# A change to a kernel

A Trainium2 kernel in Tile for eight cores. Each change is traced through the code before it is run; then its result is given, and at the end why.

## The inputs

From the reference program:

~~~python
kernel_name = 'mk_xattn_ffn_d2_seqx_r4_5739fa'
~~~

The reference program's inputs, by name, type and shape, before any split over the cores:

~~~text
x: bfloat16 [32, 128, 256]
ctx_1024: bfloat16 [32, 128, 256]
mask_BxSxS2_ff1: bfloat16 [32, 128, 128]
L0_xattn_Wq: bfloat16 [256, 256]
L0_xattn_bq: bfloat16 [256]
L0_xattn_Wk: bfloat16 [256, 256]
L0_xattn_bk: bfloat16 [256]
L0_xattn_Wv: bfloat16 [256, 256]
L0_xattn_bv: bfloat16 [256]
L0_ffn_w1: bfloat16 [1024, 256]
L0_ffn_b1: bfloat16 [1024]
L0_ffn_w2: bfloat16 [256, 1024]
L0_ffn_b2: bfloat16 [256]
L1_xattn_Wq: bfloat16 [256, 256]
L1_xattn_bq: bfloat16 [256]
L1_xattn_Wk: bfloat16 [256, 256]
L1_xattn_bk: bfloat16 [256]
L1_xattn_Wv: bfloat16 [256, 256]
L1_xattn_bv: bfloat16 [256]
L1_xattn_Wo: bfloat16 [256, 256]
L1_xattn_bo: bfloat16 [256]
L1_ffn_router_w: bfloat16 [8, 256]
L1_ffn_router_b: bfloat16 [8]
L1_ffn_experts_inter: bfloat16 [8, 256, 1024]
L1_ffn_experts_out: bfloat16 [8, 1024, 256]
~~~

## The kernel

This version passes the check below. Lines that stand in the diff are not repeated here, as marked.

~~~python
# ... lines 1 to 9 stand in the diff
ALU = mybir.AluOpType
# ... lines 11 to 208 stand in the diff
                if l == 0:
# ... lines 210 to 215 stand in the diff
                for (q0, qn, slot) in segs:
# ... lines 217 to 287 stand in the diff
        wsum = sb([64, 1], F32, "wsum")
        nc.scalar.activation(we[:], pl[0:64, 0:8], ACT.Exp, bias=nmx[:], accum_out=wsum[:])
        nc.vector.reciprocal(wsum[:], wsum[:])
        wd = sb([64, 8, 64], BF16, "wd")
        nc.vector.tensor_scalar(we[:], we[:], wsum[:], None, ALU.mult)
        nc.vector.tensor_tensor(wd[:], we[:].unsqueeze(2).to_broadcast([64, 8, 64]), ident[0:64, 0:64].unsqueeze(1).to_broadcast([64, 8, 64]), ALU.mult)
        pw = ps_m.tile([128, 8, 64], F32, name="pm", tag="pm")
        nc.tensor.matmul(pw[:], ones[0:64, :], wd[:], start=True, stop=True)
# ... lines 296 to 316 stand in the diff
        pt = ps_t.tile([64, 2, 128], BF16, name="pt", tag="pt")
        for d in range(2):
# ... lines 319 to 333 stand in the diff
~~~

## The check

Each version is built for the chip and then run in the instruction-level simulator with its race detector on. The run must end, and the outputs must be finite and agree with the reference within bounds. A version can fail by a data race, a semaphore race, a deadlock, NaN or inf, wrong values, a read of memory that it has not written, or a refusal by the build. The simulator fills memory that was never written with NaN and refuses most reads of bytes that still belong to an earlier tile. Tile gives a tile its slot at its first write; tiles of one tag take their slots in the order in which the code first writes them, while other ready work may be reordered; a deadlock over slots is found when the kernel is built.

## Change 1, to the kernel above

~~~diff
--- before.py
+++ after.py
@@ -1,9 +1,8 @@
+from contextlib import ExitStack
+import ml_dtypes
 import numpy as np
-import ml_dtypes
 import concourse.bass as bass
-import concourse.tile as tile
 from concourse import mybir
-from concourse.kernels.custom_comms.mesh import tile_mesh_allgather_device
 F32 = mybir.dt.float32
 BF16 = mybir.dt.bfloat16
 ACT = mybir.ActivationFunctionType
@@ -11,198 +10,201 @@
 AX = mybir.AxisListType
 GROUPS = [list(range(8))]
 CSC = 10000.0 / 8192.0
+ALLC = ("core_a", "core_b", "hbm")
 def input_shard_spec():
-    return {}
+    s = {k: (ALLC, None) for k in ("L0_ffn_w1", "L0_ffn_w2")}
+    s.update({"L1_xattn_" + k: (ALLC, None) for k in ("Wq", "Wk", "Wv", "Wo")})
+    return s
 def kernel(tc, ins, outs):
     nc = tc.nc
     out = outs[0]
-    ident_d = nc.inline_tensor(np.eye(128).astype(ml_dtypes.bfloat16), name="ident_c")
-    par = ((np.arange(128) // 16) % 2)
+    par = (np.arange(128) // 16) % 2
     msk = np.stack([par == 0, par == 1], 1).astype(np.float32)
     msk_d = nc.inline_tensor(np.concatenate([msk * 0.25 / CSC, msk], 1).astype(np.float32), name="parity_c")
-    pid = nc.sync.partition_id()
-    j = nc.sync.snap(pid // 2)
-    odd = nc.sync.snap(pid % 2)
-    M0 = nc.sync.snap(pid * 64)
-    H0 = nc.sync.snap(j * 896 + odd * 64 + 896)
-    F0 = nc.sync.snap(j * 896 + odd * 512 + 512)
     x2 = ins["x"][:, :, :].rearrange("b s d -> (b s) d")
     c2 = ins["ctx_1024"][:, :, :].rearrange("b s d -> (b s) d")
     m2 = ins["mask_BxSxS2_ff1"][:, :, :].rearrange("b s d -> (b s) d")
-    from contextlib import ExitStack
     with ExitStack() as es:
         P = es.enter_context(tc.sbuf_pool(name="main", bufs=1))
-        W2 = es.enter_context(tc.sbuf_pool(name="work", bufs=2))
-        PT = es.enter_context(tc.sbuf_pool(name="pt", bufs=2))
+        WK = es.enter_context(tc.sbuf_pool(name="work", bufs=2))
+        PT = es.enter_context(tc.sbuf_pool(name="pt", bufs=3))
         ps_s = es.enter_context(tc.psum_pool(name="ps_s", bufs=2))
         ps_t = es.enter_context(tc.psum_pool(name="ps_t", bufs=2))
         ps_m = es.enter_context(tc.psum_pool(name="ps_m", bufs=2))
         def sb(shape, dt, name):
             return P.tile(shape, dt, name=name)
+        GW = sb([128, 8, 770], BF16, "GW")
+        SW = sb([128, 770], BF16, "SW")
+        OUT = sb([128, 4, 256], BF16, "OUT")
+        GA = sb([128, 8, 256], BF16, "GA")
+        GM = sb([128, 8, 256], BF16, "GM")
+        GB = sb([128, 8, 512], BF16, "GB")
+        cc = es.enter_context(tc.collective(replica_groups=GROUPS, shared_outs=[GW[:], GA[:], GM[:], GB[:]], sems=4))
         xb = sb([128, 4, 256], BF16, "xb")
         ctx = sb([128, 5, 256], BF16, "ctx")
         mk = sb([128, 4, 128], BF16, "mk")
         ident = sb([128, 128], BF16, "ident")
         msk4 = sb([128, 4], F32, "msk4")
-        nc.sync.dma_start(out=xb[0:64, 0, :], in_=x2[bass.ds(M0, 64), :])
-        nc.sync.dma_start(out=xb[64:128, 0, :], in_=x2[bass.ds(H0, 64), :])
-        nc.sync.dma_start(out=xb[:, 1:4, :], in_=x2[bass.ds(F0, 384), :].rearrange("(t p) d -> p t d", p=128))
-        nc.scalar.dma_start(out=ident[:], in_=ident_d[:, :])
-        nc.scalar.dma_start(out=msk4[:], in_=msk_d[:, :])
         wn = {}
-        def load_w(eng, key, oblk, cols):
-            t = sb([128, oblk, cols], BF16, "n_" + key)
+        def load_w(eng, key):
+            t = sb([128, 2, 256], BF16, "n_" + key)
             eng.dma_start(out=t[:], in_=ins[key][:, :].rearrange("(o p) c -> p o c", p=128))
             wn[key] = t
-        load_w(nc.scalar, "L0_xattn_Wq", 2, 256)
-        load_w(nc.scalar, "L0_xattn_Wk", 2, 256)
-        cj = nc.sync.snap(j * 128)
-        cH = nc.sync.snap(j * 896 + 896)
-        nc.sync.dma_start(out=ctx[:, 0, :], in_=c2[bass.ds(cj, 128), :])
-        nc.sync.dma_start(out=ctx[:, 1, :], in_=c2[bass.ds(cH, 128), :])
-        nc.sync.dma_start(out=ctx[:, 2:5, :], in_=c2[bass.ds(F0, 384), :].rearrange("(t p) d -> p t d", p=128))
-        load_w(nc.scalar, "L0_xattn_Wv", 2, 256)
-        nc.sync.dma_start(out=mk[0:64, 0, :], in_=m2[bass.ds(M0, 64), :])
-        nc.sync.dma_start(out=mk[64:128, 0, :], in_=m2[bass.ds(H0, 64), :])
-        nc.sync.dma_start(out=mk[:, 1:4, :], in_=m2[bass.ds(F0, 384), :].rearrange("(t p) d -> p t d", p=128))
-        brow = sb([16, 128], BF16, "brow")
-        for i, key in enumerate(["L0_xattn_bq", "L0_xattn_bk", "L1_xattn_bq", "L1_xattn_bk"]):
-            nc.gpsimd.dma_start(out=brow[2 * i:2 * i + 2, :], in_=ins[key][:].rearrange("(g p) -> g p", p=128))
-        nc.gpsimd.dma_start(out=brow[8:16, :], in_=ins["L0_ffn_b1"][:].rearrange("(g p) -> g p", p=128))
-        vrow = sb([1, 5, 256], BF16, "vrow")
-        for i, key in enumerate(["L0_xattn_bv", "L0_ffn_b2", "L1_xattn_bv", "L1_xattn_bo"]):
-            nc.gpsimd.dma_start(out=vrow[0:1, i, :], in_=ins[key][:].rearrange("(a p) -> a p", a=1))
-        nc.gpsimd.dma_start(out=vrow[0:1, 4, 0:8], in_=ins["L1_ffn_router_b"][:].rearrange("(a p) -> a p", a=1))
-        load_w(nc.sync, "L0_ffn_w1", 8, 256)
-        load_w(nc.sync, "L0_ffn_w2", 2, 1024)
-        for k in ["Wk", "Wv", "Wq", "Wo"]:
-            load_w(nc.sync, "L1_xattn_" + k, 2, 256)
-        rwn = sb([8, 256], BF16, "rwn")
-        nc.sync.dma_start(out=rwn[:], in_=ins["L1_ffn_router_w"][:, :])
-        E1 = [sb([128, 2, 1024], BF16, f"e1_{e}") for e in range(8)]
-        E2 = [sb([128, 8, 256], BF16, f"e2_{e}") for e in range(8)]
-        for e in range(8):
-            nc.sync.dma_start(out=E1[e][:], in_=ins["L1_ffn_experts_inter"][e, :, :].rearrange("(k p) i -> p k i", p=128))
-            nc.sync.dma_start(out=E2[e][:], in_=ins["L1_ffn_experts_out"][e, :, :].rearrange("(k p) i -> p k i", p=128))
+        load_w(nc.scalar, "L0_xattn_Wq")
+        load_w(nc.scalar, "L0_xattn_Wk")
+        def regs(eng):
+            pid = eng.partition_id()
+            j = eng.snap(pid // 2)
+            odd = eng.snap(pid % 2)
+            return dict(M0=eng.snap(pid * 64), H0=eng.snap(j * 896 + odd * 64 + 896), F0=eng.snap(j * 896 + odd * 512 + 512),
+                        cj=eng.snap(j * 128), cH=eng.snap(j * 896 + 896))
+        rs_ = regs(nc.sync)
+        ra_ = rs_
+        def ld3(eng, dst, src):
+            return eng.dma_start(out=dst, in_=src.rearrange("(t p) d -> p t d", p=128))
+        nc.sync.dma_start(out=xb[0:64, 0, :], in_=x2[bass.ds(rs_["M0"], 64), :])
+        nc.sync.dma_start(out=xb[64:128, 0, :], in_=x2[bass.ds(rs_["H0"], 64), :])
+        ld3(nc.sync, xb[:, 1:4, :], x2[bass.ds(rs_["F0"], 384), :])
+        nc.sync.dma_start(out=ctx[:, 0, :], in_=c2[bass.ds(ra_["cj"], 128), :])
+        nc.sync.dma_start(out=ctx[:, 1, :], in_=c2[bass.ds(ra_["cH"], 128), :])
+        ld3(nc.sync, ctx[:, 2:5, :], c2[bass.ds(ra_["F0"], 384), :])
+        load_w(nc.scalar, "L0_xattn_Wv")
+        w1n = sb([128, 256], BF16, "w1n")
+        nc.scalar.dma_start(out=w1n[:], in_=ins["L0_ffn_w1"][:, :])
+        w2n = sb([32, 1024], BF16, "w2n")
+        nc.scalar.dma_start(out=w2n[:], in_=ins["L0_ffn_w2"][:, :])
+        w4n = sb([128, 256], BF16, "w4n")
+        for i, k in enumerate(["Wq", "Wk", "Wv", "Wo"]):
+            nc.scalar.dma_start(out=w4n[32 * i:32 * i + 32, :], in_=ins["L1_xattn_" + k][:, :])
+        nc.sync.dma_start(out=mk[0:64, 0, :], in_=m2[bass.ds(rs_["M0"], 64), :])
+        nc.sync.dma_start(out=mk[64:128, 0, :], in_=m2[bass.ds(rs_["H0"], 64), :])
+        ld3(nc.sync, mk[:, 1:4, :], m2[bass.ds(rs_["F0"], 384), :])
         ones = sb([128, 128], BF16, "ones")
-        nc.gpsimd.memset(ones[:], 1.0)
+        ones5 = sb([128, 512], BF16, "ones5")
+        vrow = sb([128, 9, 256], BF16, "vrow")
+        nc.vector.memset(ones[:], 1.0)
+        nc.vector.memset(vrow[:], 0.0)
+        nc.vector.memset(ones5[:], 1.0)
         b10k = sb([128, 1], F32, "b10k")
-        nc.gpsimd.memset(b10k[:], -10000.0)
+        nc.vector.memset(b10k[:], -10000.0)
         mhalf = sb([128, 4], F32, "mhalf")
-        nc.gpsimd.memset(mhalf[:], -0.5)
+        nc.vector.memset(mhalf[:], -0.5)
         V = [sb([128, 5, 16, 17], BF16, f"V{l}") for l in range(2)]
         for l in range(2):
-            nc.gpsimd.memset(V[l][:, :, :, 16:17], 1.0)
+            nc.vector.memset(V[l][:, :, :, 16:17], 1.0)
+        nc.gpsimd.affine_select(out=ident[:], in_=ones[:], compare_op=ALU.is_equal, fill=0.0, base=0, pattern=[[-1, 128]], channel_multiplier=1)
+        nc.gpsimd.dma_start(out=msk4[:], in_=msk_d[:, :])
+        VR = {}
+        for i, key in enumerate(["L0_xattn_bq", "L0_xattn_bk", "L0_xattn_bv", "L0_ffn_b2", "L1_xattn_bk", "L1_xattn_bv", "L1_xattn_bq", "L1_xattn_bo"]):
+            nc.gpsimd.dma_start(out=vrow[0:1, i, :], in_=ins[key][:].rearrange("(a p) -> a p", a=1))
+            VR[key] = i
+        nc.gpsimd.dma_start(out=vrow[0:1, 8, 0:8], in_=ins["L1_ffn_router_b"][:].rearrange("(a p) -> a p", a=1))
+        brow = sb([8, 128], BF16, "brow")
+        nc.gpsimd.dma_start(out=brow[:], in_=ins["L0_ffn_b1"][:].rearrange("(g p) -> g p", p=128))
+        rwn = sb([8, 256], BF16, "rwn")
+        nc.gpsimd.dma_start(out=rwn[:], in_=ins["L1_ffn_router_w"][:, :])
         id8k = sb([128, 4, 128], BF16, "id8k")
+        nc.vector.tensor_scalar(id8k[:], ident[:].unsqueeze(1).to_broadcast([128, 4, 128]), 8192.0, None, ALU.mult)
         def ev(eng, out_, in_):
             if eng is nc.scalar:
                 nc.scalar.copy(out_, in_)
             else:
                 eng.tensor_copy(out_, in_)
-        def transp_w(src, oblk, eng, name, func=None):
-            C = src.shape[2]
-            cb = C // 128
-            dst = sb([128, cb, oblk * 128], BF16, name)
-            if cb == 2:
-                for o0 in range(0, oblk, 4):
-                    n = min(4, oblk - o0)
-                    pt = ps_t.tile([128, cb, n * 128], BF16, name="pt", tag="pt")
-                    for o in range(n):
-                        for c in range(cb):
-                            nc.tensor.transpose(pt[:, c, o * 128:(o + 1) * 128], src[:, o0 + o, c * 128:(c + 1) * 128], ident[:])
-                    d = dst[:, :, o0 * 128:(o0 + n) * 128]
-                    if func is not None:
-                        nc.scalar.activation(d, pt[:], func)
-                    else:
-                        ev(eng, d, pt[:])
-            else:
-                for c0 in range(0, cb, 4):
-                    pt = ps_t.tile([128, 4, oblk * 128], BF16, name="pt", tag="pt")
-                    for c in range(4):
-                        for o in range(oblk):
-                            nc.tensor.transpose(pt[:, c, o * 128:(o + 1) * 128], src[:, o, (c0 + c) * 128:(c0 + c + 1) * 128], ident[:])
-                    ev(eng, dst[:, c0:c0 + 4, :], pt[:])
+        def transp_w(src, eng, name):
+            dst = sb([128, 2, 256], BF16, name)
+            pt = ps_t.tile([128, 2, 256], BF16, name="pt", tag="pt")
+            for o in range(2):
+                for c in range(2):
+                    nc.tensor.transpose(pt[:, c, o * 128:(o + 1) * 128], src[:, o, c * 128:(c + 1) * 128], ident[:])
+            ev(eng, dst[:], pt[:])
             return dst
-        def layernorm_T(X, name, tiles=(0, 1, 2, 3)):
-            st = W2.tile([128, 4, 6], F32, name="st", tag="st")
-            mv = W2.tile([128, 4, 2], F32, name="mv", tag="mv")
-            for t in tiles:
-                nc.vector.bn_stats(st[:, t, :], X[:, t, :])
-                nc.vector.bn_aggr(mv[:, t, :], st[:, t, :])
-            rs = W2.tile([128, 4], F32, name="rs", tag="rs")
-            ve = W2.tile([128, 4], F32, name="ve", tag="ve")
+        st = sb([128, 4, 4, 6], F32, "st")
+        mv = sb([128, 4, 4, 2], F32, "mv")
+        rs = sb([128, 4, 4], F32, "rs")
+        ve = sb([128, 4, 4], F32, "ve")
+        xnT = [sb([128, 2, 512], BF16, f"xnT{i}") for i in range(4)]
+        def ln_stats(k, X, t):
+            nc.vector.bn_stats(st[:, k, t, :], X[:, t, :])
+            nc.vector.bn_aggr(mv[:, k, t, :], st[:, k, t, :])
+        def ln_rest(k, X, tiles, eng):
             a, b = tiles[0], tiles[-1] + 1
-            nc.gpsimd.tensor_scalar(ve[:, a:b], mv[:, a:b, 1], 1e-5, None, ALU.add)
-            nc.gpsimd.tensor_tensor(rs[:, a:b], ve[:, a:b], mhalf[:, a:b], ALU.pow)
-            xn = W2.tile([128, 4, 256], BF16, name="xn", tag="xn")
-            xT = W2.tile([128, 2, 512], BF16, name="xT", tag="xT")
-            pt = ps_t.tile([128, 2, 512], BF16, name="pt", tag="pt")
-            for t in tiles:
-                nc.vector.tensor_scalar(xn[:, t, :], X[:, t, :], mv[:, t, 0:1], rs[:, t:t + 1], ALU.subtract, ALU.mult)
-                for c in range(2):
-                    nc.tensor.transpose(pt[:, c, t * 128:(t + 1) * 128], xn[:, t, c * 128:(c + 1) * 128], ident[:])
-            nc.scalar.copy(xT[:, :, a * 128:b * 128], pt[:, :, a * 128:b * 128])
-            return xT
-        pb = ps_t.tile([128, 16], BF16, name="pt", tag="pt")
-        nc.tensor.transpose(pb[:, 0:16], brow[0:16, :], ident[0:16, 0:16])
-        bcol = sb([128, 16], F32, "bcol")
-        nc.vector.tensor_copy(bcol[:], pb[:, 0:16])
-        for i in range(4):
-            nc.gpsimd.tensor_scalar(id8k[:, i, :], ident[:], 8192.0, None, ALU.mult)
-        wqT = [None, None]; wkT = [None, None]; wvT = [None, None]
-        wqT[0] = transp_w(wn["L0_xattn_Wq"], 2, nc.vector, "wq0T")
-        X = sb([128, 4, 256], F32, "X")
-        xT0 = layernorm_T(xb, "ln0")
-        wkT[0] = transp_w(wn["L0_xattn_Wk"], 2, nc.vector, "wk0T")
-        wvT[0] = transp_w(wn["L0_xattn_Wv"], 2, nc.vector, "wv0T")
+            nc.gpsimd.tensor_scalar(ve[:, k, a:b], mv[:, k, a:b, 1], 1e-5, None, ALU.add)
+            nc.gpsimd.tensor_tensor(rs[:, k, a:b], ve[:, k, a:b], mhalf[:, a:b], ALU.pow)
+            xn = WK.tile([128, 4, 256], BF16, name="xn", tag="xn")
+            pt = ps_t.tile([128, 2, len(tiles) * 128], BF16, name="pt", tag="pt")
+            for i, t in enumerate(tiles):
+                nc.vector.tensor_scalar(xn[:, t, :], X[:, t, :], mv[:, k, t, 0:1], rs[:, k, t:t + 1], ALU.subtract, ALU.mult)
+                for c in range(2):
+                    nc.tensor.transpose(pt[:, c, i * 128:(i + 1) * 128], xn[:, t, c * 128:(c + 1) * 128], ident[:])
+            ev(eng, xnT[k][:, :, a * 128:b * 128], pt[:])
+        wT0 = {}
+        def lhs_w(l, k, c, g):
+            if l == 0:
+                return wT0[k][:, c, g * 128:(g + 1) * 128]
+            return WQK[:, c, ("Wq", "Wk").index(k), 128 * g:128 * g + 128]
+        def rhs_w(l, k, c):
+            if l == 0:
+                return wT0[k][:, c, :]
+            m = "Wq Wk Wv Wo".split().index(k)
+            o = 512 + c * 128 + m * 32
+            return GW[:, :, o:o + 32]
+        al1 = sb([128, 8], F32, "al1")
+        WQK = sb([128, 2, 2, 256], BF16, "WQK")
         cT = sb([128, 2, 640], BF16, "cT")
-        for s0, n in ((0, 2), (2, 3)):
-            pt = ps_t.tile([128, 2, n * 128], BF16, name="pt", tag="pt")
-            for s in range(n):
-                for c in range(2):
-                    nc.tensor.transpose(pt[:, c, s * 128:(s + 1) * 128], ctx[:, s0 + s, c * 128:(c + 1) * 128], ident[:])
-            nc.scalar.copy(cT[:, :, s0 * 128:(s0 + n) * 128], pt[:])
         KT = [sb([128, 2, 640], BF16, f"KT{l}") for l in range(2)]
         Q = [[sb([128, 2, 512], BF16, f"Q{l}_{p}") for p in range(2)] for l in range(2)]
-        def make_q(l, xT):
+        def make_cT(slots, eng):
+            n = len(slots)
+            pt = ps_t.tile([128, 2, n * 128], BF16, name="pt", tag="pt")
+            for i, s in enumerate(slots):
+                for c in range(2):
+                    nc.tensor.transpose(pt[:, c, i * 128:(i + 1) * 128], ctx[:, s, c * 128:(c + 1) * 128], ident[:])
+            ev(eng, cT[:, :, slots[0] * 128:(slots[0] + n) * 128], pt[:])
+        def make_q(l, tiles):
+            n = len(tiles) * 128
+            a = tiles[0] * 128
+            pm = ps_m.tile([128, 2, n], F32, name="pm", tag="pm")
+            br = vrow[:, VR[f"L{l}_xattn_bq"], :]
+            for g in range(2):
+                for c in range(2):
+                    nc.tensor.matmul(pm[:, g, :], lhs_w(l, "Wq", c, g), xnT[2 * l][:, c, a:a + n], start=c == 0, stop=False)
+                nc.tensor.matmul(pm[:, g, :], br[:, g * 128:(g + 1) * 128], ones5[:, 0:n], start=False, stop=True)
+            nc.vector.tensor_scalar(Q[l][0][:, :, a:a + n], pm[:], msk4[:, 2 * l:2 * l + 1], None, ALU.mult)
+            nc.scalar.activation(Q[l][1][:, :, a:a + n], pm[:], ACT.Copy, scale=msk4[:, 2 * l + 1:2 * l + 2])
+        def make_k(l, slots, eng):
+            n = len(slots) * 128
+            a = slots[0] * 128
+            br = vrow[:, VR[f"L{l}_xattn_bk"], :]
             for g in range(2):
                 pm = ps_m.tile([128, 512], F32, name="pm", tag="pm")
                 for c in range(2):
-                    nc.tensor.matmul(pm[:], wqT[l][:, c, g * 128:(g + 1) * 128], xT[:, c, :], start=c == 0, stop=c == 1)
-                for p in range(2):
-                    mcol = msk4[:, (2 * l + p):(2 * l + p) + 1]
-                    nc.vector.tensor_scalar(Q[l][p][:, g, :], pm[:], bcol[:, 4 * l + g:4 * l + g + 1], mcol, ALU.add, ALU.mult)
-        def make_kv(l):
-            for g in range(2):
-                for s0, n in ((0, 256), (256, 384)):
-                    pm = ps_m.tile([128, 512], F32, name="pm", tag="pm")
-                    for c in range(2):
-                        nc.tensor.matmul(pm[:, 0:n], wkT[l][:, c, g * 128:(g + 1) * 128], cT[:, c, s0:s0 + n], start=c == 0, stop=c == 1)
-                    nc.scalar.activation(KT[l][:, g, s0:s0 + n], pm[:, 0:n], ACT.Identity, bias=bcol[:, 4 * l + 2 + g:4 * l + 3 + g])
-            for s0, n in ((0, 2), (2, 2), (4, 1)):
-                pm = ps_m.tile([128, 2, 256], F32, name="pm", tag="pm")
-                for s in range(n):
-                    for c in range(2):
-                        nc.tensor.matmul(pm[:, s, :], cT[:, c, (s0 + s) * 128:(s0 + s + 1) * 128], wvT[l][:, c, :], start=c == 0, stop=False)
-                    nc.tensor.matmul(pm[:, s, :], ones[0:1, :], vrow[0:1, 2 * l, :], start=False, stop=True)
-                nc.vector.tensor_copy(V[l][:, s0:s0 + n, :, 0:16], pm[:, 0:n, :].rearrange("p s (h d) -> p s h d", h=16))
-        den = [sb([128, 4, 16], F32, f"den{l}") for l in range(2)]
+                    nc.tensor.matmul(pm[:, 0:n], lhs_w(l, "Wk", c, g), cT[:, c, a:a + n], start=c == 0, stop=False)
+                nc.tensor.matmul(pm[:, 0:n], br[:, g * 128:(g + 1) * 128], ones5[:, 0:n], start=False, stop=True)
+                ev(eng, KT[l][:, g, a:a + n], pm[:, 0:n])
+        def make_v(l, slots, eng):
+            n = len(slots)
+            pm = ps_m.tile([128, 2, 256], F32, name="pm", tag="pm")
+            for i, s in enumerate(slots):
+                for c in range(2):
+                    nc.tensor.matmul(pm[:, i, :], cT[:, c, s * 128:(s + 1) * 128], rhs_w(l, "Wv", c), start=c == 0, stop=False)
+                nc.tensor.matmul(pm[:, i, :], ones[:], vrow[:, VR[f"L{l}_xattn_bv"], :], start=False, stop=True)
+            ev(eng, V[l][:, slots[0]:slots[0] + n, :, 0:16], pm[:, 0:n, :].rearrange("p s (h d) -> p s h d", h=16))
         rec = [sb([128, 4, 16], F32, f"rec{l}") for l in range(2)]
-        def attention(l, t, res_out):
+        def attn_scores(l, t):
             Pt = PT.tile([128, 4, 4, 128], BF16, name="Pt", tag="Pt")
             segs = ((0, 64, 0), (64, 64, 1)) if t == 0 else ((0, 128, t + 1),)
             for half in range(2):
                 S = ps_s.tile([128, 2, 4, 128], F32, name="S", tag="S")
-                for s2 in range(2):
-                    s = half * 2 + s2
-                    if l == 0:
+                if l == 0:
+                    for s2 in range(2):
                         nc.tensor.matmul(S[:, s2, :, :], mk[:, t, :], id8k[:], start=True, stop=False, skip_group_check=True)
-                    for g in range(2):
+                for g in range(2):
+                    for (q0, qn, slot) in segs:
                         for p in range(2):
-                            hs = g * 2 + p
-                            for (q0, qn, slot) in segs:
+                            for s2 in range(2):
+                                s = half * 2 + s2
                                 nc.tensor.matmul(
-                                    S[:, s2, hs, q0:q0 + qn],
+                                    S[:, s2, g * 2 + p, q0:q0 + qn],
                                     KT[l][32 * s:32 * s + 32, g, slot * 128:slot * 128 + 128],
                                     Q[l][p][32 * s:32 * s + 32, g, t * 128 + q0:t * 128 + q0 + qn],
                                     start=l == 1, stop=True, skip_group_check=True)
@@ -210,6 +212,8 @@
                     nc.scalar.activation(Pt[:, half * 2:half * 2 + 2, :, :], S[:], ACT.Exp, bias=b10k[:], scale=CSC)
                 else:
                     nc.scalar.activation(Pt[:, half * 2:half * 2 + 2, :, :], S[:], ACT.Exp, scale=0.25)
+            return Pt, segs
+        def attn_av(l, t, Pt, segs, res_out):
             O = ps_m.tile([128, 16, 17], F32, name="pm", tag="pm")
             for h in range(16):
                 s, p, g = (h % 8) // 2, h % 2, h // 8
@@ -217,71 +221,147 @@
                     nc.tensor.matmul(O[q0:q0 + qn, h, :], Pt[:, s, g * 2 + p, q0:q0 + qn], V[l][:, slot, h, :], start=True, stop=True, skip_group_check=True)
             nc.vector.reciprocal(rec[l][:, t, :], O[:, :, 16])
             nc.vector.tensor_tensor(res_out, O[:, :, 0:16], rec[l][:, t, :].unsqueeze(2).to_broadcast([128, 16, 16]), ALU.mult)
-        make_q(0, xT0)
-        make_kv(0)
-        for t in range(4):
-            tmp = W2.tile([128, 16, 16], F32, name="tmp", tag="tmp")
-            attention(0, t, tmp[:])
+        X = sb([128, 4, 256], F32, "X")
+        def attn0(t):
+            Pt, segs = attn_scores(0, t)
+            tmp = WK.tile([128, 16, 16], F32, name="tmp", tag="tmp")
+            attn_av(0, t, Pt, segs, tmp[:])
             nc.gpsimd.tensor_tensor(X[:, t, :], tmp[:].rearrange("p h d -> p (h d)"), xb[:, t, :], ALU.add)
-        al1 = sb([128, 8], F32, "al1")
-        nc.vector.tensor_reduce(al1[:], wn["L0_ffn_w1"][:], AX.X, ALU.add, apply_absolute_value=True)
-        nc.gpsimd.tensor_scalar(al1[:], al1[:], 1.0 / 256, None, ALU.mult)
-        w1T = transp_w(wn["L0_ffn_w1"], 8, nc.scalar, "w1T", func=ACT.Sign)
-        al2 = sb([128, 2], F32, "al2")
-        nc.vector.tensor_reduce(al2[:], wn["L0_ffn_w2"][:], AX.X, ALU.add, apply_absolute_value=True)
-        nc.gpsimd.tensor_scalar(al2[:], al2[:], 1.0 / 1024, None, ALU.mult)
-        w2s = sb([128, 2, 1024], BF16, "w2s")
-        for d in range(2):
-            nc.scalar.activation(w2s[:, d, :], wn["L0_ffn_w2"][:, d, :], ACT.Sign)
-            nc.gpsimd.tensor_scalar(w2s[:, d, :], w2s[:, d, :], al2[:, d:d + 1], None, ALU.mult)
-        w2T = transp_w(w2s, 2, nc.vector, "w2T")
-        for l, k in ((1, "Wk"), (1, "Wv"), (1, "Wq")):
-            tt = transp_w(wn["L1_xattn_" + k], 2, nc.vector, k + "1T")
-            {"Wk": wkT, "Wv": wvT, "Wq": wqT}[k][1] = tt
-        woT = transp_w(wn["L1_xattn_Wo"], 2, nc.vector, "woT")
-        make_kv(1)
-        xT1 = layernorm_T(X, "ln1")
+        wT0["Wq"] = transp_w(wn["L0_xattn_Wq"], nc.vector, "wq0T")
+        A, B = (0, 1), (2, 3)
+        for t in A:
+            ln_stats(0, xb, t)
+        ln_rest(0, xb, A, nc.vector)
+        wT0["Wk"] = transp_w(wn["L0_xattn_Wk"], nc.scalar, "wk0T")
+        make_cT((0, 1, 2), nc.scalar)
+        make_q(0, A)
+        make_k(0, (0, 1, 2), nc.scalar)
+        wT0["Wv"] = transp_w(wn["L0_xattn_Wv"], nc.vector, "wv0T")
+        make_v(0, (0, 1), nc.vector)
+        make_v(0, (2,), nc.vector)
+        for t in B:
+            ln_stats(0, xb, t)
+        def weight_prep():
+            al = sb([128, 2], F32, "al")
+            nc.vector.tensor_reduce(al[:, 0:1], w1n[:], AX.X, ALU.add, apply_absolute_value=True)
+            nc.vector.tensor_scalar(al[:, 0:1], al[:, 0:1], 1.0 / 256, None, ALU.mult)
+            nc.vector.tensor_copy(SW[:, 768:769], al[:, 0:1])
+            nc.vector.tensor_tensor(SW[:, 769:770], al[:, 0:1], SW[:, 768:769], ALU.subtract)
+            pt = ps_t.tile([128, 2, 128], BF16, name="pt", tag="pt")
+            for c in range(2):
+                nc.tensor.transpose(pt[:, c, :], w1n[:, c * 128:(c + 1) * 128], ident[:])
+            nc.scalar.activation(SW[:, 0:256], pt[:].rearrange("p c h -> p (c h)"), ACT.Sign)
+            pt = ps_t.tile([128, 2, 128], BF16, name="pt", tag="pt")
+            for c in range(2):
+                nc.tensor.transpose(pt[:, c, :], w4n[:, c * 128:(c + 1) * 128], ident[:])
+            nc.scalar.copy(SW[:, 512:768], pt[:].rearrange("p c h -> p (c h)"))
+            w2s = sb([32, 1024], BF16, "w2s")
+            nc.vector.tensor_reduce(al[0:32, 1:2], w2n[:], AX.X, ALU.add, apply_absolute_value=True)
+            nc.vector.tensor_scalar(al[0:32, 1:2], al[0:32, 1:2], 1.0 / 1024, None, ALU.mult)
+            nc.scalar.activation(w2s[:], w2n[:], ACT.Sign)
+            nc.vector.tensor_scalar(w2s[:], w2s[:], al[0:32, 1:2], None, ALU.mult)
+            pt = ps_t.tile([128, 8, 32], BF16, name="pt", tag="pt")
+            for b in range(8):
+                nc.tensor.transpose(pt[:, b, :], w2s[:, b * 128:(b + 1) * 128], ident[0:32, 0:32])
+            nc.vector.tensor_copy(SW[:, 256:512], pt[:].rearrange("p c h -> p (c h)"))
+            cc.remote_dma_broadcast_einops(GW[:], SW[:], remote_sem=cc.sems[0], repeat="R p f -> S p R f")
+            cc.wait_inc(cc.sems[0], 16, acquire=[GW[:]])
+            for c in range(2):
+                o = 512 + c * 128
+                nc.vector.tensor_copy(
+                    WQK[:, c, :, :].rearrange("p m (r o) -> p r m o", r=8),
+                    GW[:, :, o:o + 64].rearrange("p r (m o) -> p r m o", m=2))
+            nc.vector.tensor_tensor(al1[:], GW[:, :, 768], GW[:, :, 769], ALU.add)
+        attn0(0)
+        weight_prep()
+        ln_rest(0, xb, B, nc.vector)
+        make_q(0, B)
+        make_cT((3, 4), nc.vector)
+        make_k(0, (3, 4), nc.vector)
+        make_v(0, (3, 4), nc.vector)
+        attn0(1)
+        for t in A:
+            ln_stats(1, X, t)
+        bcol = sb([128, 8], F32, "bcol")
+        pb = ps_t.tile([128, 8], BF16, name="pt", tag="pt")
+        nc.tensor.transpose(pb[:, 0:8], brow[0:8, :], ident[0:8, 0:8])
+        nc.vector.tensor_copy(bcol[:], pb[:, 0:8])
+        rwT = sb([128, 2, 8], BF16, "rwT")
+        prw = ps_t.tile([128, 2, 8], BF16, name="pt", tag="pt")
+        for c in range(2):
+            nc.tensor.transpose(prw[:, c, :], rwn[0:8, c * 128:(c + 1) * 128], ident[0:8, 0:8])
+        nc.vector.tensor_copy(rwT[:], prw[:])
+        E1 = [sb([128, 2, 1024], BF16, f"e1_{e}") for e in range(8)]
+        E2 = [sb([128, 8, 256], BF16, f"e2_{e}") for e in range(8)]
+        for e in range(8):
+            nc.sync.dma_start(out=E1[e][:], in_=ins["L1_ffn_experts_inter"][e, :, :].rearrange("(k p) i -> p k i", p=128))
+            nc.sync.dma_start(out=E2[e][:], in_=ins["L1_ffn_experts_out"][e, :, :].rearrange("(k p) i -> p k i", p=128))
+        attn0(2)
+        ln_rest(1, X, A, nc.vector)
+        make_k(1, (0, 1, 2), nc.vector)
+        attn0(3)
+        make_v(1, (0, 1), nc.vector)
+        make_v(1, (2,), nc.vector)
+        make_k(1, (3, 4), nc.vector)
+        make_v(1, (3, 4), nc.vector)
         hT = sb([128, 8, 512], BF16, "hT")
-        for b in range(8):
-            pm = ps_m.tile([128, 512], F32, name="pm", tag="pm")
-            for c in range(2):
-                nc.tensor.matmul(pm[:], w1T[:, c, b * 128:(b + 1) * 128], xT1[:, c, :], start=c == 0, stop=c == 1)
-            nc.scalar.activation(hT[:, b, :], pm[:], ACT.Gelu, bias=bcol[:, 8 + b:9 + b], scale=al1[:, b:b + 1])
-        for t in range(4):
+        def ffn_h(tiles):
+            n = len(tiles) * 128
+            a = tiles[0] * 128
+            for q in range(2):
+                S = ps_s.tile([128, 4, 256], F32, name="S", tag="S")
+                for i in range(4):
+                    b = 4 * q + i
+                    for c in range(2):
+                        nc.tensor.matmul(S[:, i, 0:n], GW[:, b, c * 128:(c + 1) * 128], xnT[1][:, c, a:a + n], start=c == 0, stop=c == 1)
+                    nc.scalar.activation(hT[:, b, a:a + n], S[:, i, 0:n], ACT.Gelu, bias=bcol[:, b:b + 1], scale=al1[:, b:b + 1])
+        def ffn_o(t):
             pm = ps_m.tile([128, 512], F32, name="pm", tag="pm")
             for b in range(8):
-                nc.tensor.matmul(pm[:, 0:256], hT[:, b, t * 128:(t + 1) * 128], w2T[:, b, :], start=b == 0, stop=False)
-            nc.tensor.matmul(pm[:, 0:256], ones[0:1, :], vrow[0:1, 1, :], start=False, stop=True)
+                nc.tensor.matmul(pm[:, 0:256], hT[:, b, t * 128:(t + 1) * 128], GW[:, :, 256 + b * 32:256 + b * 32 + 32], start=b == 0, stop=False)
+            nc.tensor.matmul(pm[:, 0:256], ones[:], vrow[:, VR["L0_ffn_b2"], :], start=False, stop=True)
             nc.vector.tensor_tensor(X[:, t, :], X[:, t, :], pm[:, 0:256], ALU.add)
-        xT2 = layernorm_T(X, "ln2")
-        make_q(1, xT2)
-        OUT = sb([128, 4, 256], BF16, "OUT")
-        for t in range(4):
-            at = W2.tile([128, 256], BF16, name="at", tag="at")
-            attention(1, t, at[:].rearrange("p (h d) -> p h d", h=16))
+            ln_stats(2, X, t)
+        ffn_h(A)
+        for t in B:
+            ln_stats(1, X, t)
+        ln_rest(1, X, B, nc.vector)
+        for t in A:
+            ffn_o(t)
+        ffn_h(B)
+        ln_rest(2, X, A, nc.vector)
+        make_q(1, A)
+        for t in B:
+            ffn_o(t)
+        def attn1(t):
+            Pt, segs = attn_scores(1, t)
+            at = WK.tile([128, 256], BF16, name="at", tag="at")
+            attn_av(1, t, Pt, segs, at[:].rearrange("p (h d) -> p h d", h=16))
             pt = ps_t.tile([128, 2, 128], BF16, name="pt", tag="pt")
             for c in range(2):
                 nc.tensor.transpose(pt[:, c, :], at[:, c * 128:(c + 1) * 128], ident[:])
-            aT = W2.tile([128, 2, 128], BF16, name="aT", tag="aT")
+            aT = WK.tile([128, 2, 128], BF16, name="aT", tag="aT")
             nc.vector.tensor_copy(aT[:], pt[:])
             pm = ps_m.tile([128, 512], F32, name="pm", tag="pm")
             for c in range(2):
-                nc.tensor.matmul(pm[:, 0:256], aT[:, c, :], woT[:, c, :], start=c == 0, stop=False)
-            nc.tensor.matmul(pm[:, 0:256], ones[0:1, :], vrow[0:1, 3, :], start=False, stop=True)
-            if t == 0:
-                nc.vector.tensor_tensor(X[:, t, :], X[:, t, :], pm[:, 0:256], ALU.add)
-            else:
-                nc.vector.tensor_tensor(OUT[:, t, :], X[:, t, :], pm[:, 0:256], ALU.add)
-        prw = ps_t.tile([128, 2, 8], BF16, name="pt", tag="pt")
-        for c in range(2):
-            nc.tensor.transpose(prw[:, c, :], rwn[0:8, c * 128:(c + 1) * 128], ident[0:8, 0:8])
-        rwT = sb([128, 2, 8], BF16, "rwT")
-        nc.vector.tensor_copy(rwT[:], prw[:])
-        xT3 = layernorm_T(X, "ln3", tiles=(0,))
+                nc.tensor.matmul(pm[:, 0:256], aT[:, c, :], rhs_w(1, "Wo", c), start=c == 0, stop=False)
+            nc.tensor.matmul(pm[:, 0:256], ones[:], vrow[:, VR["L1_xattn_bo"], :], start=False, stop=True)
+            dst = X[:, t, :] if t == 0 else OUT[:, t, :]
+            nc.vector.tensor_tensor(dst, X[:, t, :], pm[:, 0:256], ALU.add)
+        o2 = out[:, :, :].rearrange("b s d -> (b s) d")
+        attn1(0)
+        ln_rest(2, X, B, nc.vector)
+        make_q(1, B)
+        attn1(1)
+        cc.remote_dma_broadcast_einops(GA[:], OUT[:, 1, :], remote_sem=cc.sems[1], repeat="R p f -> S p R f")
+        cc.wait_inc(cc.sems[1], 16, acquire=[GA[:]])
+        ln_stats(3, X, 0)
+        ln_rest(3, X, (0,), nc.scalar)
+        xT3 = xnT[3]
         pl = ps_m.tile([128, 512], F32, name="pm", tag="pm")
         for c in range(2):
             nc.tensor.matmul(pl[0:64, 0:8], xT3[:, c, 0:64], rwT[:, c, :], start=c == 0, stop=False)
-        nc.tensor.matmul(pl[0:64, 0:8], ones[0:1, 0:64], vrow[0:1, 4, 0:8], start=False, stop=True)
+        nc.tensor.matmul(pl[0:64, 0:8], ones[:, 0:64], vrow[:, 8, 0:8], start=False, stop=True)
         nmx = sb([64, 1], F32, "nmx")
         nc.vector.tensor_reduce(nmx[:], pl[0:64, 0:8], AX.X, ALU.max, negate=True)
         we = sb([64, 8], F32, "we")
@@ -296,21 +376,29 @@
         xg = sb([128, 2, 8, 64], BF16, "xg")
         for c in range(2):
             nc.vector.tensor_tensor(xg[:, c, :, :], pw[:], xT3[:, c, 0:64].unsqueeze(1).to_broadcast([128, 8, 64]), ALU.mult)
-        he = [sb([128, 8, 64], BF16, f"he{e}") for e in range(8)]
-        for e in range(8):
-            ph = ps_s.tile([128, 8, 64], F32, name="S", tag="S")
-            for b in range(8):
-                for c in range(2):
-                    nc.tensor.matmul(ph[:, b, :], E1[e][:, c, b * 128:(b + 1) * 128], xg[:, c, e, :], start=c == 0, stop=c == 1)
-            if e % 2 == 0:
-                nc.scalar.activation(he[e][:], ph[:], ACT.Relu)
-            else:
-                nc.vector.tensor_scalar(he[e][:], ph[:], 0.0, None, ALU.max)
+        he = [sb([128, 2, 8, 64], BF16, f"he{e}") for e in range(4)]
+        def moe_h(ep):
+            ph = ps_s.tile([128, 2, 8, 64], F32, name="S", tag="S")
+            for i in range(2):
+                for b in range(8):
+                    for c in range(2):
+                        nc.tensor.matmul(ph[:, i, b, :], E1[2 * ep + i][:, c, b * 128:(b + 1) * 128], xg[:, c, 2 * ep + i, :], start=c == 0, stop=c == 1)
+                if i == 0:
+                    nc.scalar.activation(he[ep][:, i, :, :], ph[:, i, :, :], ACT.Relu)
+                else:
+                    nc.vector.tensor_scalar(he[ep][:, i, :, :], ph[:, i, :, :], 0.0, None, ALU.max)
+        attn1(2)
+        moe_h(0)
+        attn1(3)
+        cc.remote_dma_broadcast_einops(GB[:], OUT[:, 2:4, :].rearrange("p t d -> p (t d)"), remote_sem=cc.sems[2], repeat="R p f -> S p R f")
+        cc.wait_inc(cc.sems[2], 16, acquire=[GB[:]])
+        for ep in range(1, 4):
+            moe_h(ep)
         po = [ps_m.tile([128, 64], F32, name="pm", tag="pm") for d in range(2)]
         for e in range(8):
             for b in range(8):
                 for d in range(2):
-                    nc.tensor.matmul(po[d][:], E2[e][:, b, d * 128:(d + 1) * 128], he[e][:, b, :], start=(e == 0 and b == 0), stop=(e == 7 and b == 7))
+                    nc.tensor.matmul(po[d][:], E2[e][:, b, d * 128:(d + 1) * 128], he[e // 2][:, e % 2, b, :], start=(e == 0 and b == 0), stop=(e == 7 and b == 7))
         oT = sb([128, 2, 64], BF16, "oT")
         for d in range(2):
             nc.vector.tensor_copy(oT[:, d, :], po[d][:])
@@ -319,15 +407,15 @@
             nc.tensor.transpose(pt[:, d, :], oT[:, d, :], ident[:])
         nc.vector.tensor_copy(OUT[64:128, 0, :], X[64:128, 0, :])
         nc.vector.tensor_tensor(OUT[0:64, 0, :], X[0:64, 0, :], pt[:].rearrange("p d c -> p (d c)"), ALU.add)
-        G1 = sb([128, 8, 768], BF16, "G1")
-        G0 = sb([128, 8, 256], BF16, "G0")
-        tile_mesh_allgather_device(tc, G1[:], OUT[:, 1:4, :].rearrange("p t d -> p (t d)"), "R p f -> S p R f", replica_groups=GROUPS)
-        tile_mesh_allgather_device(tc, G0[:], OUT[:, 0, :], "R p f -> S p R f", replica_groups=GROUPS)
-        o2 = out[:, :, :].rearrange("b s d -> (b s) d")
+        cc.remote_dma_broadcast_einops(GM[:], OUT[:, 0, :], remote_sem=cc.sems[3], repeat="R p f -> S p R f")
+        cc.wait_inc(cc.sems[3], 16, acquire=[GM[:]])
+        ob = o2[512:4096, :].rearrange("(j b p) d -> j p b d", j=4, p=128)
+        for jj in range(4):
+            nc.sync.dma_start(out=ob[jj, :, 0:5:4, :], in_=GA[:, 2 * jj:2 * jj + 2, :])
         for r in range(8):
-            f0 = (r // 2) * 896 + (r % 2) * 512 + 512
-            nc.sync.dma_start(out=o2[f0:f0 + 384, :].rearrange("(t p) d -> p t d", p=128), in_=G1[:, r, :].rearrange("p (t d) -> p t d", t=3))
-        nc.sync.dma_start(out=o2[0:512, :].rearrange("(r p) d -> p r d", p=64), in_=G0[0:64, :, :])
+            f0 = (r // 2) * 896 + (r % 2) * 512 + 512 + 128
+            nc.sync.dma_start(out=o2[f0:f0 + 256, :].rearrange("(t p) d -> p t d", p=128), in_=GB[:, r, :].rearrange("p (t d) -> p t d", t=2))
+        nc.sync.dma_start(out=o2[0:512, :].rearrange("(r p) d -> p r d", p=64), in_=GM[0:64, :, :])
         for jj in range(4):
             h0 = jj * 896 + 896
-            nc.sync.dma_start(out=o2[h0:h0 + 128, :].rearrange("(r p) d -> p r d", p=64), in_=G0[64:128, 2 * jj:2 * jj + 2, :])
+            nc.sync.dma_start(out=o2[h0:h0 + 128, :].rearrange("(r p) d -> p r d", p=64), in_=GM[64:128, 2 * jj:2 * jj + 2, :])
~~~

### Trace

1. Hunks in order.
 - Header and `input_shard_spec`: imports change, and six weight tensors become sharded.
 - Setup: new `GW`, `SW`, `GA`, `GM`, `GB`, `OUT` moved up, a `tc.collective` with four semaphores, new loads, `ident` by `affine_select`, and `vrow` widened to 128 rows.
 - Helpers: layernorm split into `ln_stats`/`ln_rest`; `make_q`, `make_k`, `make_v` take tile lists and add biases by matmul; the score loop is reordered.
 - Body: `weight_prep` gathers weights, and the stages are interleaved in halves A and B.
 - Tail: experts run in pairs through tag `S`, with three output gathers and new output DMAs.

2. Shard shapes. `L0_ffn_w1` was loaded as 8 blocks of 128 rows, so one of eight shards has 128 rows and fills `w1n [128, 256]`. `L0_ffn_w2` had 256 rows, so 32 fill `w2n [32, 1024]`. Each L1 weight gives 32 rows, and `w4n[32 * i:32 * i + 32, :]` covers 0–127 for i=0..3. All sizes agree.

3. Is every byte of `SW` written before it is sent? Sign writes 0:256, the w2 copy 256:512, the w4 copy 512:768, and the two scales go to 768 and 769. That is all 770 columns. `al[:, 0:1]` is read only after its reduce; in column 1 only rows 0–31 are written and read. No unwritten byte is sent.

4. Do the gathered indices mean the right weights? For w1, block b is rank b, so `GW[:, b, c * 128:(c + 1) * 128]` is input chunk c by 128 hidden units, and `al1[:, b]` belongs to the same rank. For w2, block b of rank r lies at 256+32b. `GW[:, :, 256 + b * 32:256 + b * 32 + 32]` therefore lists 8×32 = 256 outputs in rank order; b=7 ends at 512. For w4, the transposed column is m*32+o. With c=1 and Wo, `rhs_w` starts at 512+128+96=736 and ends at 768. `WQK` copies the first 64 columns as m=0,1, which are Wq and Wk. The layouts match.

5. Bias matmuls. `vrow` is zeroed, then DMAs fill row 0 of rows 0..8. `ones[:]` against `vrow` sums over 128 partitions, where only row 0 is nonzero, giving the bias. In `make_q`, `br` is stationary and `ones5[:, 0:n]` moving, so the bias lands per output partition. The memset and the DMAs touch the same tile, and Tile orders them. `VR` gives 0..7 and the router bias is row 8. Correct values.

6. PSUM space. `S` is 2·4·128·4 = 4096 bytes, two banks, times two bufs: four. `pt` is at most one bank: `make_cT` with three slots is 1536 bytes. `pm` is one bank: `make_q` with n=256 is 2048. Total 4+2+2 = 8 banks, which fits. `ffn_h` and `moe_h` also use 4096-byte `S` tiles, and no matmul output crosses a bank: i=1 in `ffn_h` ends at 2048, and expert i in `moe_h` has its own bank.

7. Accumulation groups. The Trainium skill's PSUM page says a starting matmul clears the bits of the whole bank on the quadrants written. Can one group cut another? In `make_q`, g=0 finishes its three matmuls before g=1 starts; `make_v`, `ffn_h` and `moe_h` likewise close each group first. `po[0]` and `po[1]` are interleaved, but each is a separate tile in its own bank. In layer 0 scores, the mask matmul starts each s2 bank once over all 512 columns, and later ones use `start=l == 1`, false. Nothing is lost.

8. The reordered score loop alternates s2, hence row tiles. Could two row tiles hit one bank? The same PSUM page warns that different row tiles may not write one bank at once. `S[:, s2, ...]` occupies 2048 bytes per s2, so s=0 goes to the first bank and s=1 to the second, and for half=1, s=2 and s=3 go to another `S` tile. Each bank sees one 32-row tile after the full-height mask matmul. The mask matmul was already followed by row-tiled matmuls in the same bank. No collision follows.

9. Are data ready by stage? `attn0(0)` uses slots 0 and 1; K covers 0,1,2 and V has 0,1 and 2. `attn0(1)` uses slot 2. `attn0(2)` and `attn0(3)` use slots 3 and 4, made earlier with `make_q(0, B)`. `ln_rest(1, X, A)` follows `attn0(1)`. `ffn_h(A)` writes hT columns 0:256, read by `ffn_o` for t=0,1. Stats 1 for B are taken before `ffn_o(B)` changes X. `make_q(1, B)` precedes `attn1(1)`, though t=1 needs only A. `xn` writes only its half, and only that half is transposed. Each read has its writer.

10. Slots. `pl` and `pw` hold the two `pm` slots until Exp and the `xg` products, which need neither `attn1(2)` nor later work. `attn1(2)`'s `O` then takes the first. `po` needs two slots after `attn1(3)`; both earlier tenants are released by their X or `OUT` adds. `Pt` has three slots. No cycle appears.

11. Engine legality. GpSimd does `affine_select`, pow and adds on SBUF only; PSUM reads go to Vector or Scalar. Narrow PSUM writes are only transposes with even widths. Every `tensor_tensor` has at most one PSUM input.

12. Gathers. Each uses its own semaphore, `cc.sems[0]` to `cc.sems[3]`, once, with `wait_inc(..., 16, acquire=...)` on its own buffer, so increments of one gather cannot meet another's wait. Buffers are never rewritten, so a fast sender cannot overwrite data being read. `OUT[:, 1, :]`, `OUT[:, 2:4, :]` and `OUT[:, 0, :]` are sent after their writers in code and not rewritten. Whether 16 is the full count of eight senders rests in the collective's definition, which is not printed; the same number at all four suggests two per sender. The Trainium skill does not say.

13. Output rows. `o2[512:4096]` has 3584 = 4·7·128 rows. Tile 1 of a core starts at j·896+odd·512 relative, which is b=0 or 4, matched by `0:5:4`. GB starts 128 later for 256 rows: b=1,2 or 5,6. GM's upper half goes to j·896+896, relative 384, b=3. All seven blocks are covered once; GM's lower half covers 0:512.

14. SBUF growth is small: about 32 KiB of gather buffers, against removed full weights and `G1`/`G0`.

15. No printed line yields a fault. The riskiest new access is every rank's read of `GW` after remote writes, closed by `cc.wait_inc(cc.sems[0], 16, acquire=[GW[:]])` with a private semaphore. The leftover doubt is that count and the unseen collective. The forecast is a pass.

Verdict before the run: it passes the check (chance of passing: 77 in 100).

### Result

The version passed the check.

## Why change 1 passed

A near version produced NaN or inf:

~~~text
concourse.bass_interp.WorkerFailure: Worker process crashed during simulation: 6 (exit code 1)
Worker 6 raised bass_rust.NonfiniteError: SW_113 has 1 nan elements, 0.0010146103896103895%
~~~

From that version to this one:

~~~diff
--- before.py
+++ after.py
@@ -149,4 +149,5 @@
             o = 512 + c * 128 + m * 32
             return GW[:, :, o:o + 32]
+        al1 = sb([128, 8], F32, "al1")
         WQK = sb([128, 2, 2, 256], BF16, "WQK")
         cT = sb([128, 2, 640], BF16, "cT")
@@ -244,5 +245,7 @@
             al = sb([128, 2], F32, "al")
             nc.vector.tensor_reduce(al[:, 0:1], w1n[:], AX.X, ALU.add, apply_absolute_value=True)
-            nc.vector.tensor_scalar(SW[:, 768:770].bitcast(F32), al[:, 0:1], 1.0 / 256, None, ALU.mult)
+            nc.vector.tensor_scalar(al[:, 0:1], al[:, 0:1], 1.0 / 256, None, ALU.mult)
+            nc.vector.tensor_copy(SW[:, 768:769], al[:, 0:1])
+            nc.vector.tensor_tensor(SW[:, 769:770], al[:, 0:1], SW[:, 768:769], ALU.subtract)
             pt = ps_t.tile([128, 2, 128], BF16, name="pt", tag="pt")
             for c in range(2):
@@ -269,4 +272,5 @@
                     WQK[:, c, :, :].rearrange("p m (r o) -> p r m o", r=8),
                     GW[:, :, o:o + 64].rearrange("p r (m o) -> p r m o", m=2))
+            nc.vector.tensor_tensor(al1[:], GW[:, :, 768], GW[:, :, 769], ALU.add)
         attn0(0)
         weight_prep()
@@ -311,5 +315,5 @@
                     for c in range(2):
                         nc.tensor.matmul(S[:, i, 0:n], GW[:, b, c * 128:(c + 1) * 128], xnT[1][:, c, a:a + n], start=c == 0, stop=c == 1)
-                    nc.scalar.activation(hT[:, b, a:a + n], S[:, i, 0:n], ACT.Gelu, bias=bcol[:, b:b + 1], scale=GW[:, b, 768:770].bitcast(F32))
+                    nc.scalar.activation(hT[:, b, a:a + n], S[:, i, 0:n], ACT.Gelu, bias=bcol[:, b:b + 1], scale=al1[:, b:b + 1])
         def ffn_o(t):
             pm = ps_m.tile([128, 512], F32, name="pm", tag="pm")
~~~

The place most likely to break is the scale that travels inside a bfloat16 gather buffer. `SW` is `[128, 770]` BF16, and its last two columns carry one fp32 quantity, the mean absolute weight. The near version wrote its four bytes with `SW[:, 768:770].bitcast(F32)`. Read back as BF16, the low half is arbitrary mantissa bits. If bits 14 to 7 of the fp32 word are all ones and bits 6 to 0 are not all zero, the half is a BF16 NaN.

The message reports one NaN element in `SW_113`, at 0.00101%. One of 128 × 770 = 98560 elements is 0.0010146%, which matches. Such a pattern is rare, which fits a single hit among the 128 partitions on worker 6. The message does not name the column, but the repair changes only how the two scale columns are written and read. The percentage counts BF16 elements, so the finiteness of `SW` was judged here as BF16.

The passing version stores two real BF16 numbers: `nc.vector.tensor_copy(SW[:, 768:769], al[:, 0:1])` and the residual from `ALU.subtract` in `SW[:, 769:770]`. Both are finite for a finite mean. After the gather, `nc.vector.tensor_tensor(al1[:], GW[:, :, 768], GW[:, :, 769], ALU.add)` rebuilds the scale in fp32, and Gelu reads `scale=al1[:, b:b + 1]`. On the chip the bitcast bytes would only be copied and reread as fp32; not run.

The trace in hindsight. The forecast was right. Step 3 came nearest: it checked that all 770 columns are written, and step 4 that `al1[:, b]` matches its rank. Neither asked whether the two scale columns are finite as BF16, the point that the near version exposes.

Step 12 holds. It left the count of 16 to the unseen collective and guessed two per sender; that guess is right, since each of these broadcasts with `repeat=` is a push in which each of the eight senders adds 2 to every receiver's semaphore. Step 15 calls the wait the closing line; that holds, since `acquire=[GW[:]]` makes later reads of `GW` wait.

Step 14 is false: "about 32 KiB of gather buffers". Per partition `GW` is 12320 bytes, `GA` and `GM` 4096 each, `GB` 8192: 28704 bytes, about 28 KiB.

Step 10 is false in "both earlier tenants are released by their X or `OUT` adds". The tenants before `po` are the `O` and the `pm` of `attn1(3)`. The `pm` is released by its `OUT` add, but `O` is released by the multiply into `at`. The conclusion that no cycle appears stands.

To carry over. When fp32 bytes are packed into a BF16 tile by `bitcast` and then read or sent as BF16, check whether each half can be a NaN pattern at that dtype, since the simulator judged `SW` that way; a value plus a BF16 residual stays finite.
